# Attention-weighted feature statistics, then self-attention, cross-attention and an MLP

A Trainium2 kernel in raw Bass, and a series of changes to it. Each change is traced through the code, then its result is given.

The kernel handles eight batches in three parts. `layer0` normalises the input with attention-weighted means and second moments, `attention` makes sixteen runs (eight of self-attention, then eight of cross-attention), and `mlp` finishes. Each part gives every engine its own instruction stream, and ordering between engines comes from counting semaphores that DMAs and compute instructions raise on completion. Within a part the eight PSUM banks have fixed roles. In `attention`, bank `TB` is shared in turn by the transposed inputs that `turn_x` writes and the reciprocal softmax sums that `turn_sums` writes, and the scalar engine copies each out before the next write.

## The inputs

The reference program's inputs, by name, type and shape:

~~~text
x: float32 [8, 256, 512]
ctx_2048: float32 [8, 256, 512]
mask_Bx1x2048_bf1: bool [8, 1, 512]
mask_1x1xSxS2_fc1: float32 [1, 1, 256, 256]
mask_Bx1xSxS2_ff1: float32 [8, 1, 256, 256]
L0_xattn_Wq: float32 [256, 256]
L0_xattn_bq: float32 [256]
L0_xattn_Wk: float32 [256, 256]
L0_xattn_bk: float32 [256]
L0_xattn_Wv: float32 [256, 256]
L0_xattn_bv: float32 [256]
L1_xattn_ln1_s: float32 [512]
L1_xattn_ln1_b: float32 [512]
L1_xattn_w_qkv: float32 [512, 1536]
L1_xattn_b_qkv: float32 [1536]
L1_xattn_w_ao: float32 [512, 512]
L1_xattn_b_ao: float32 [512]
L1_xattn_ln2_s: float32 [512]
L1_xattn_ln2_b: float32 [512]
L1_xattn_w_q: float32 [512, 512]
L1_xattn_b_q: float32 [512]
L1_xattn_w_kv: float32 [512, 1024]
L1_xattn_b_kv: float32 [1024]
L1_xattn_w_co: float32 [512, 512]
L1_xattn_b_co: float32 [512]
L1_xattn_ln3_s: float32 [512]
L1_xattn_ln3_b: float32 [512]
L1_xattn_w1: float32 [512, 2048]
L1_xattn_b1: float32 [2048]
L1_xattn_w2: float32 [2048, 512]
L1_xattn_b2: float32 [512]
~~~

## The kernel

This version passes the check below. Parts that the changes do not touch are left out, as marked.

~~~python
from contextlib import ExitStack
import numpy as np
import concourse.bass as bass
from concourse import mybir
F32 = mybir.dt.float32
F32R = mybir.dt.float32r
U8 = mybir.dt.uint8
ALU = mybir.AluOpType
ACT = mybir.ActivationFunctionType
AX = mybir.AxisListType.X
P = 128
NB = 8
S = 256
D = 512
NH = 16
SB = S // P
DC = D // P
HG = 4
NG = NH // HG
QD = P // HG
HD0 = S // NH
HD1 = D // NH
FF = 4 * D
FC = FF // P
EPS = 1e-5
FAR = 1.0e30
OFF = 10000.0
NEVER = 3.0e38
DMA = 16
NEG_LO, IS_LOW, ONE_AT, FAR_AT, FAR_OFF = range(5)
class Count:
    def __init__(self, sem, per, before=0):
        self.sem, self.per, self.before = sem, per, before
    def at(self, batch, k):
        return batch * self.per + (self.before + k)
# ... lines 36 to 41 left out
    def __init__(self, sem):
        self.sem, self.n, self.base = sem, 0, 0
    def start(self, base):
        self.base, self.n = base, 0
    def after(self):
        self.n += 1
        return self.base + self.n
# ... lines 49 to 66 left out
def layer0(nc, d, g):
    GROUPS = NB * NG
    LAG = 12
    RING, PROBS, OUTS = 4, 4, 3
    FINISH = 5
    X, ident, row, moments, ps = g["X"], g["ident"], g["row"], g["moments"], g["ps"]
    SC, ST, VB, MB = 0, 4, 6, 7
# ... lines 74 to 87 left out
    with ExitStack() as ctx:
        def sb(name, shape, dt=F32):
            return ctx.enter_context(nc.sbuf_tensor(name, shape, dt))
        def sem(name):
            return g["whole"].enter_context(nc.semaphore("l0_" + name))
# ... lines 93 to 162 left out
        def taken(eng, name, n):
            eng.wait_ge(s_free, number[(name, n)] + 1)
        def made(eng, name, n):
            eng.wait_ge(s_item, number[(name, n)] + 1)
        def regrouped(n, k):
            return (n - k + OUTS) // OUTS * 6 * DMA
        def rows_of(n):
            return slice(QD * n, QD * (n + 1))
        with nc.Block() as block:
            @block.sync
            def _(eng):
                def load(b):
                    eng.dma_start(c_in[:, b % 2, :, :], d["ctx"][b].rearrange("(h p) t -> p h t", p=P)).then_inc(s_load[b % 2], DMA)
                    eng.dma_start(X[:, b, :, :], d["x"][b].rearrange("(h p) t -> p h t", p=P)).then_inc(s_load[b % 2], DMA)
                def regroup(n):
# ... lines 178 to 181 left out
                    for k in range(2):
                        head = HG * G + 2 * p + k
                        at = HD0 * (head % (NH // 2))
                        base = 2 * QD * k
                        eng.dma_start(d["sums0"][b % 2, head:head + 1, :], v_out[base + 2 * HD0:base + 2 * HD0 + 1, n % OUTS, :])\
                           .then_inc(s_re[n % OUTS], DMA)
                        for j, dst in enumerate((mean_in, second)):
                            eng.dma_start(dst[at:at + HD0, b % 2, G // 2, :], v_out[base + HD0 * j:base + HD0 * (j + 1), n % OUTS, :])\
                               .then_inc(s_re[n % OUTS], DMA)
                for dst, src in ((w0, d["w0"]), (b0, d["b0"]), (row, d["row"]), (ident, d["ident"]), (bv0, d["bv0"])):
                    eng.dma_start(dst[:], src).then_inc(s_set, DMA)
                load(0)
                eng.dma_start(m_in[:], d["mask0"].rearrange("b o t -> o b t").broadcast_to([P, NB, D])).then_inc(s_bits, DMA)
                load(1)
                for dst, src in ((g["gb"], d["gb"]), (g["b_feat"], d["b_feat"]), (g["b1"], d["b1"]),
                                 (g["w_self"], d["w_self"])):
                    eng.dma_start(dst[:], src).then_inc(s_big, DMA)
                def shares_in(b):
                    for k in range(OUTS):
                        eng.wait_ge(s_re[k], regrouped(2 * NG * (b + 1) - 1, k))
                    eng.dma_start(z[:], d["sums0"][b % 2].rearrange("h (a e) -> (h a) e", a=P // NH)).then_inc(s_z, DMA)
                def shares_out(b):
                    eng.wait_ge(s_rz, b + 1)
                    eng.dma_start(d["shares0"][b % 2].rearrange("h (a e) -> (h a) e", a=P // NH), z[:]).then_inc(s_rd, DMA)
                    if b:
                        eng.wait_ge(s_fin, FINISH * (b - 1) + 2)
                    eng.wait_ge(s_rd, (b + 1) * DMA)
                    for c in range(SB):
                        eng.dma_start(rz[:, c, :], d["shares0"][b % 2, NH // 2 * c:NH // 2 * (c + 1), None, :]
                                      .broadcast_to([NH // 2, HD0, D])).then_inc(s_rw, DMA)
                for w in range(2, GROUPS + 3):
                    n, b = w - 2, w // NG - 1
# ... lines 214 to 226 left out
            def _(eng):
                def item(name, n, parts=(0, 1)):
                    at = number[(name, n)]
                    if at and 0 in parts:
                        eng.wait_ge(s_free, at)
                    bank = ps[:, MB, :]
                    b, G = n // NG, n % NG
                    if name in "qk":
                        if G == 0 and 0 in parts:
                            eng.wait_ge(s_load[b % 2], 2 * DMA * (b // 2 + 1))
                        for c in parts:
                            src = X[:, b, c, :] if name == "q" else c_in[:, b % 2, c, :]
                            mm = eng.matmul(bank, (wq if name == "q" else wk)[:, c, P * G:P * (G + 1)], src,
                                            start=(c == 0), stop=(c == SB - 1))
                    elif name == "v":
                        if n % 2 == 0:
                            eng.wait_ge(s_load[n // 2 % 2], 2 * DMA * (n // 4 + 1))
                        for t in range(DC):
                            for c in range(SB):
                                mm = eng.matmul(bank[:, P * t:P * (t + 1)], c_in[:, n // 2 % 2, c, P * t:P * (t + 1)],
                                                wv[:, c, P * (n % 2):P * (n % 2 + 1)], start=(c == 0), stop=(c == SB - 1))
                    else:
                        eng.wait_ge(s_wide, n + 1)
                        eng.matmul(bank, ident_r[:], q2[:, n % 2, :], start=True, stop=False)
                        for j in range(DC):
                            mm = eng.matmul(bank[:, P * j:P * (j + 1)], wide[:, j, :], ident_r[:], start=False,
                                            stop=(j == DC - 1))
                    if 1 in parts:
                        mm.then_inc(s_item, 1)
                def scores(N, half):
                    n, j, p = N // 8, N % 4, N % 8 // 4
# ... lines 258 to 263 left out
                    if half:
                        mm.then_inc(s_score, 1)
                def turned(M, half):
                    n, c, p = M // 8, M % 4, M % 8 // 4
# ... lines 268 to 273 left out
                    if half:
                        mm.then_inc(s_st, 1)
                def weighted(M):
                    n, c, p = M // 8, M % 4, M % 8 // 4
                    b, G = n // NG, n % NG
                    if c == 0:
                        eng.wait_ge(s_sq, 2 * b + G // 2 + 1)
                        if 2 * n + p:
                            eng.wait_ge(s_vout, 2 * n + p)
                    eng.wait_ge(s_exp, M + 1)
                    for k in range(2):
                        mm = eng.matmul(ps[2 * QD * k:2 * QD * (k + 1), VB, :], v[:, c, HG * G + 2 * p + k, :],
                                        prob[:, M % PROBS, k, :], start=(c == 0), stop=(c == DC - 1))
                    mm.then_inc(s_pv, 1)
                eng.wait_ge(s_set, 5 * DMA)
                item("k", 0)
                item("q", 0)
                for w in range(GROUPS + 3):
                    for s in range(8):
                        N = 8 * w + s
                        M = N - LAG
                        if w < GROUPS:
                            if s == 0:
                                eng.wait_ge(s_k1, w + 1)
# ... lines 298 to 318 left out
            def _(eng):
# ... lines 320 to 339 left out
                def low_k(n):
                    taken(eng, "k", n)
                    eng.scalar_tensor_tensor(out=k2[:, n % RING, :], in0=raw_k[:], scalar=row[:, IS_LOW:IS_LOW + 1], in1=far[:],
                                             op0=ALU.mult, op1=ALU.add).then_inc(s_k2, 1)
# ... lines 344 to 348 left out
                def maxima(N):
                    n, j, p, at = N // 8, N % 4, N % 8 // 4, SC + 2 * (N % 2)
                    eng.wait_ge(s_score, N + 1)
                    eng.tensor_reduce(nmax[:, n % 2, j, 2 * p:2 * p + 2], ps[:, at:at + 2, :], AX, ALU.max,
                                      negate=True).then_inc(s_max, 1)
                def spread_maxima(n):
                    eng.wait_ge(s_max, 8 * n + 8)
# ... lines 356 to 363 left out
                def values(n):
                    b, hf = n // 2, n % 2
                    made(eng, "v", n)
                    if b:
                        eng.wait_ge(s_pv, 8 * (NG * (b - 1) + 2 * hf + 2))
                    half = slice(NH // 2 * hf, NH // 2 * (hf + 1))
                    eng.tensor_tensor(v[:, :, half, 0:HD0],
                                      ps[:, MB, :].rearrange("p (c h e) -> p c h e", c=DC, e=HD0),
                                      bv0[:, P * hf:P * (hf + 1)].rearrange("p (h e) -> p h e", e=HD0)[:, None, :, :]
                                      .broadcast_to([P, DC, NH // 2, HD0]), ALU.add).then_inc(s_free, 1)
                def masked_x(b, h):
                    if h == 0:
# ... lines 376 to 380 left out
                def squares_of_x(b, h):
                    eng.tensor_tensor_reduce(scrap[:], X[:, b, h, :], X[:, b, h, :], 1.0, 0.0,
                                             ALU.mult, ALU.add, sums[:, b, 1, h:h + 1]).then_inc(links.sem, 1)
                    eng.wait_ge(links.sem, links.after())
                def moments_of_x(b):
                    eng.reciprocal(cnt[:, b, 1:2], cnt[:, b, 0:1]).then_inc(links.sem, 1)
                    eng.wait_ge(links.sem, links.after())
                    eng.tensor_scalar(x_mean[:, b, :], sums[:, b, 0, :], cnt[:, b, 1:2], None, ALU.mult).then_inc(links.sem, 1)
                    eng.wait_ge(links.sem, links.after())
                    eng.tensor_scalar(x_var[:, b, :], sums[:, b, 1, :], cnt[:, b, 1:2], None, ALU.mult).then_inc(links.sem, 1)
                    eng.wait_ge(links.sem, links.after())
                    eng.tensor_tensor(sums[:, b, 2, :], x_mean[:, b, :], x_mean[:, b, :], ALU.mult).then_inc(links.sem, 1)
# ... lines 393 to 396 left out
                def shares(b):
                    eng.wait_ge(s_z, DMA * (b + 1))
                    eng.reciprocal(z[:], z[:]).then_inc(s_rz, 1)
                def positive_variance(b):
                    eng.wait_ge(s_fin, FINISH * b + 3)
                    eng.tensor_scalar(std_a[:], std_a[:], 0.0, None, ALU.max).then_inc(s_relu, 1)
                def normal_x(b):
                    eng.wait_ge(s_root, b + 1)
                    eng.reciprocal(x_var[:, b, :], x_var[:, b, :]).then_inc(links.sem, 1)
                    eng.wait_ge(links.sem, links.after())
                    for h in range(SB):
# ... lines 408 to 410 left out
                def last_mask(b, h):
                    eng.wait_ge(s_fin, FINISH * (b + 1))
                    eng.tensor_tensor(X[:, b, h, :], X[:, b, h, :], mask[:, b % 3, :], ALU.mult).then_inc(links.sem, 1)
                    eng.wait_ge(links.sem, links.after())
                    eng.bn_stats(six[:], X[:, b, h, :]).then_inc(links.sem, 1)
                    eng.wait_ge(links.sem, links.after())
                    eng.bn_aggr(two[:], six[:]).then_inc(links.sem, 1)
                    eng.wait_ge(links.sem, links.after())
                    eng.tensor_scalar(moments[:, b, h, :], two[:], 1.0, None, ALU.mult)
                eng.wait_ge(s_set, 5 * DMA)
                eng.tensor_scalar(b0[:, 0, :], b0[:, 0, :], float(HD0) ** -0.5, None, ALU.mult).then_inc(s_b0, 1)
                eng.memset(v[:, :, :, 2 * HD0:4 * HD0], 1.0).then_inc(s_ones, 1)
                eng.tensor_copy(ident_r[:], ident[:])
                eng.wait_ge(s_bits, DMA)
                masks(0)
                high_k(0)
                low_k(0)
                both_q(0)
                for w in range(GROUPS + 6):
# ... lines 430 to 465 left out
            def _(eng):
# ... lines 467 to 471 left out
                def take_q(n):
# ... lines 473 to 477 left out
                    G = n % NG
# ... lines 479 to 481 left out
                def second_q(n):
# ... lines 483 to 485 left out
                    eng.activation(q2[:, n % 2, :], raw_q[:], ACT.Identity, bias=row[:, ONE_AT:ONE_AT + 1],
                                   scale=row[:, IS_LOW:IS_LOW + 1]).then_inc(s_q2, 1)
                def take_turn(n):
                    made(eng, "turn", n)
                    if n >= 2:
                        eng.wait_ge(s_st, 8 * (n - 2) + 8)
                    eng.activation(q2m[:, n % 2, :], ps[:, MB, :], ACT.Copy).then_inc(s_free, 1)
                def take_values(n):
                    eng.wait_ge(s_pv, 4 * n + 4)
                    if n >= OUTS:
                        eng.wait_ge(s_re[n % OUTS], n // OUTS * 6 * DMA)
                    eng.activation(v_out[:, n % OUTS, :], ps[:, VB, :], ACT.Copy).then_inc(s_vout, 1)
                def mean_squared(b):
                    eng.wait_ge(s_fin, FINISH * b + 1)
                    eng.activation(std_a[:], mean_a[:], ACT.Square).then_inc(s_msq, 1)
                def roots(b):
                    eng.wait_ge(s_relu, b + 1)
                    eng.wait_ge(s_stat, b + 1)
                    eng.activation(std_a[:], std_a[:], ACT.Sqrt)
                    eng.activation(x_var[:, b, :], x_var[:, b, :], ACT.Sqrt).then_inc(s_root, 1)
# ... lines 506 to 508 left out
                for w in range(GROUPS + 6):
                    b = w // NG
                    for s in range(8):
                        M = 8 * w + s - LAG
# ... lines 513 to 527 left out
            def _(eng):
                def squares(n):
                    taken(eng, "v", n)
                    half = slice(NH // 2 * (n % 2), NH // 2 * (n % 2 + 1))
                    vv = v[:, :, half, 0:HD0]
                    eng.tensor_tensor(v[:, :, half, HD0:2 * HD0], vv, vv, ALU.mult).then_inc(s_sq, 1)
                def finish_shares(b, k):
                    if k == 0:
                        for k in range(OUTS):
                            eng.wait_ge(s_re[k], regrouped(2 * NG * b + 2 * NG - 1, k))
                        eng.wait_ge(s_rw, (b + 1) * SB * DMA)
                        eng.tensor_tensor(mean_a[:], mean_in[:, b % 2, :, :], rz[:], ALU.mult).then_inc(s_fin, 1)
                    else:
                        eng.tensor_tensor(second[:, b % 2, :, :], second[:, b % 2, :, :], rz[:], ALU.mult).then_inc(s_fin, 1)
                def finish_variance(b):
                    eng.wait_ge(s_msq, b + 1)
                    eng.wait_ge(s_fin, FINISH * b + 2)
                    eng.tensor_tensor(std_a[:], second[:, b % 2, :, :], std_a[:], ALU.subtract).then_inc(s_fin, 1)
# ... lines 546 to 562 left out
                    if w % NG == 0 and 0 < b < NB:
                        squares(2 * b)
                    if w % NG == 0 and 0 <= b - 2 < NB:
                        finish_x(b - 2, 0)
                        finish_x(b - 2, 1)
                    if w % NG == 2 and b < NB:
                        squares(2 * b + 1)
def attention(nc, d, g):
    STEPS, UNITS, RUNS = 16, 8, 2 * NB
    X, ident, moments, rstd, ps = g["X"], g["ident"], g["moments"], g["rstd"], g["ps"]
    SC, PT, OB, IB, TB = 0, 2, 4, 6, 7
    SCALE = float(HD1) ** -0.5
    AHEAD = [("q", 0), ("k", 0), ("v", 0), ("q", 1), ("k", 1)]
    def weights_of(run):
        w, wo = (g["w_self"], g["wo_self"]) if run < NB else (g["w_cross"], g["w_cross"][:, :, 3 * D:4 * D])
        return {"q": w[:, :, 0:D], "k": w[:, :, D:2 * D], "v": w[:, :, 2 * D:3 * D], "out": wo}
    def item_at(run, m):
        if m == 1 and run < RUNS:
            return ("v", 1, run)
        if m in (3, 5) and run:
            return ("out", m // 5, run - 1)
        at = {7: ("q", 0), 9: ("k", 0), 11: ("q", 1), 13: ("k", 1), 15: ("v", 0)}
        if m in at and run + 1 < RUNS:
            return at[m] + (run + 1,)
        return None
# ... lines 588 to 590 left out
    with ExitStack() as ctx:
        def sb(name, shape, dt=F32):
            return ctx.enter_context(nc.sbuf_tensor("at_" + name, shape, dt))
        def sem(name):
            return g["whole"].enter_context(nc.semaphore("at_" + name))
# ... lines 596 to 601 left out
        high = sb("high", [P, 2, 2, S], F32R)
        q_stack = sb("q_stack", [3 * QD, HG, NG, S], F32R)
        k_stack = sb("k_stack", [3 * QD, HG, NG, S], F32R)
        v = sb("v", [P, SB, D])
        t = sb("t", [P, 2, 2, S])
        nmax = sb("nmax", [P, 4, 2])
        prob = sb("prob", [P, 2, 2, S])
        probT = sb("probT", [P, 2, HG, SB, P])
        z = sb("z", [P, 2, SB, HG])
        rz = sb("rz", [P, SB, HG, QD])
        rz_wide = sb("rz_wide", [P, S])
        heads = sb("heads", [P, NG, S])
        part = sb("part", [P, D])
        six = sb("six", [P, 6])
        two = sb("two", [P, 2])
        s_rows = sem("rows")
        s_wo = sem("wo")
        s_w = sem("w")
        s_in = sem("in")
# ... lines 621 to 648 left out
        def made(eng, *x):
            eng.wait_ge(s_item, number[x] + 1)
        def taken(eng, *x):
            eng.wait_ge(s_free, number[x] + 1)
        def copied(eng, run, m):
            eng.wait_ge(s_cpv, 4 * run + m // 4 + 1)
            eng.wait_ge(s_cpa, 12 * run + m - m // 4)
        def stack(eng, run, name, n, parts):
# ... lines 657 to 659 left out
            for a in parts:
                src = ((high, low, high) if name == "q" else (high, high, low))[a]
                for h in range(HG):
                    eng.dma_start(dst[QD * a:QD * (a + 1), h, 2 * n:2 * n + 2, :].bitcast(F32),
                                  src[QD * h:QD * (h + 1), k, :, :].bitcast(F32)).then_inc(done, DMA)
        def stacked(eng, run, name, n):
            eng.wait_ge(s_stack[name, n], 2 * HG * DMA * (run + 1))
            eng.wait_ge(s_third[name, n], HG * DMA * (run + 1))
        with nc.Block() as block:
            @block.sync
# ... lines 670 to 689 left out
            def _(eng):
                def scores(run, m):
# ... lines 692 to 695 left out
                    for i in range(2):
                        mm = eng.matmul(ps[:, SC + p, S * i:S * (i + 1)], q_stack[:, 2 * p + i, T, P * j:P * (j + 1)],
                                        k_stack[:, 2 * p + i, T, :], start=True, stop=True)
                    mm.then_inc(s_score, 1)
                def turn(run, m):
                    if m >= 2:
# ... lines 702 to 704 left out
                    for i in range(2):
                        for c in range(SB):
                            k = SB * i + c
                            mm = eng.transpose(ps[:, PT + m % 2, P * k:P * (k + 1)], prob[:, m % 2, i, P * c:P * (c + 1)],
                                               ident[:])
                    mm.then_inc(s_turn, 1)
                def pv(run, u):
                    T, j = u // 2, u % 2
                    copied(eng, run, 2 * u + 1)
                    if u % 4 == 0:
                        taken(eng, "v", u // 4, run)
                    if j == 0 and (run or T >= 2):
                        eng.wait_ge(s_norm, NG * run + T - 1)
                    for c in range(SB):
                        for k in range(HG):
                            mm = eng.matmul(ps[QD * k:QD * (k + 1), OB + T % 2, P * j:P * (j + 1)],
                                            v[:, c, QD * (HG * T + k):QD * (HG * T + k + 1)], probT[:, u % 2, k, c, :],
                                            start=(c == 0), stop=(c == SB - 1))
                    mm.then_inc(s_pv, 1)
                def item(name, n, run, parts=(0, 1)):
                    at = number[name, n, run]
                    if 0 in parts and at:
                        eng.wait_ge(s_free, at)
                    bank = ps[:, IB, :]
                    w = weights_of(run)[name]
                    if (name, n) == ("q", 0) and 0 in parts:
                        eng.wait_ge(s_x, 2 * run + 2)
                        if run == NB:
                            eng.wait_ge(s_w, DMA)
                    if (name, n) == ("k", 0) and 0 in parts and run >= NB:
                        eng.wait_ge(s_ctx, DMA * (run - NB + 1))
                    src = xT if name == "q" or run < NB else ctxT
                    if name in "qk":
                        for T in parts:
                            for c in range(DC):
                                mm = eng.matmul(bank[:, S * T:S * (T + 1)], w[:, c, P * (2 * n + T):P * (2 * n + T + 1)],
                                                src[:, c, :], start=(c == 0), stop=(c == DC - 1))
                    elif name == "v":
                        for s in parts:
                            for c in range(DC):
                                mm = eng.matmul(bank[:, S * s:S * (s + 1)], src[:, c, P * s:P * (s + 1)],
                                                w[:, c, S * n:S * (n + 1)], start=(c == 0), stop=(c == DC - 1))
                    else:
                        if n == 0 and 0 in parts:
                            eng.wait_ge(s_norm, NG * (run + 1))
                            if run == 0:
                                eng.wait_ge(s_wo, DMA)
                        for T in range(NG // 2 * parts[0], NG // 2 * (parts[-1] + 1)):
                            mm = eng.matmul(bank, heads[:, T, P * n:P * (n + 1)], w[:, T, :], start=(T == 0), stop=(T == NG - 1))
                    if 1 in parts:
                        mm.then_inc(s_item, 1)
                def turn_x(run, n):
                    eng.wait_ge(s_xn, SB * (run + 1))
                    if n:
                        eng.wait_ge(s_x, 2 * run + 1)
                    for c in range(2):
                        for s in range(SB):
                            mm = eng.transpose(ps[:, TB, S * c + P * s:S * c + P * (s + 1)],
                                               xn[:, s, P * (2 * n + c):P * (2 * n + c + 1)], ident[:])
                    mm.then_inc(s_turned, 1)
                def turn_sums(run, T):
                    if T == 0 and run + 1 < RUNS:
                        eng.wait_ge(s_x, 2 * run + 4)
                    eng.wait_ge(s_rz, NG * run + T + 1)
                    if run or T:
                        eng.wait_ge(s_taken, NG * run + T)
                    for j in range(SB):
                        mm = eng.transpose(ps[:, TB, P * j:P * (j + 1)],
                                           rz[:, j, :, :].rearrange("p h e -> p (h e)"), ident[:])
                    mm.then_inc(s_sums, 1)
                turn_x(0, 0)
                turn_x(0, 1)
                for name, n in AHEAD[:4]:
                    item(name, n, 0)
                scores(0, 0)
                scores(0, 1)
                item(*AHEAD[4], 0)
                for run in range(RUNS):
                    for m in range(STEPS):
                        eng.wait_ge(s_exp, STEPS * run + m + 1)
                        if m + 2 < STEPS:
                            scores(run, m + 2)
                        elif run + 1 < RUNS:
                            scores(run + 1, m + 2 - STEPS)
                        turn(run, m)
                        if m % 2 == 0 and m:
                            pv(run, m // 2 - 1)
                        if m in (2, 3) and run + 1 < RUNS:
                            if m == 2 and run:
                                eng.wait_ge(s_taken, NG * run)
                            turn_x(run + 1, m - 2)
                        for part, step in enumerate((m + 1, m)):
                            if step % 2 and item_at(run, step):
                                item(*item_at(run, step), (part,))
                        if m % 4 == 1 and m > 1:
                            turn_sums(run, m // 4 - 1)
                    pv(run, UNITS - 1)
                    turn_sums(run, NG - 1)
                item("out", 0, RUNS - 1)
                item("out", 1, RUNS - 1)
            @block.vector
            def _(eng):
                links = Links(s_link)
                links.start(0)
                def mask_off(n):
                    eng.tensor_scalar(off[:], mask[:, n, :, :], -1.0, 1.0, ALU.mult, ALU.add).then_inc(s_off, 1)
                    eng.wait_ge(s_off, 2 * n + 1)
                    eng.tensor_scalar(off[:], off[:], OFF, None, ALU.mult).then_inc(s_off, 1)
                    eng.wait_ge(s_off, 2 * n + 2)
                def mask_of(run):
                    return 0 if run < NB else run - NB + 1
# ... lines 816 to 826 left out
                def variances(layer, n, first, last):
                    eng.tensor_scalar(rstd[:, layer, first:last, :], moments[:, first:last, :, 1], EPS, None, ALU.add)\
                       .then_inc(s_var, 1)
                def reciprocals(layer, n, first, last):
                    eng.wait_ge(s_root, n + 1)
                    eng.reciprocal(rstd[:, layer, first:last, :], rstd[:, layer, first:last, :]).then_inc(s_rstd, 1)
                    eng.wait_ge(s_rstd, n + 1)
                def layer_norm(run):
                    b = run % NB
                    for s in range(SB):
                        eng.tensor_scalar(xn[:, s, :], X[:, b, s, :], moments[:, b, s, 0:1],
                                          rstd[:, run // NB, b, s:s + 1], ALU.subtract, ALU.mult).then_inc(s_xn, 1)
                def high_parts(run, name, n):
                    k = 0 if name == "q" else 1
                    taken(eng, name, n, run)
                    eng.tensor_copy(high[:, k, :, :], low[:, k, :, :].bitcast(F32)).then_inc(s_hi, 1)
                def values(run, n):
                    made(eng, "v", n, run)
                    if run:
                        eng.wait_ge(s_pv, UNITS * (run - 1) + 4 * n + 4)
                    b_v = g["b_row"][:, 2 * (run // NB), S * n:S * (n + 1)]
                    eng.tensor_tensor(v[:, :, S * n:S * (n + 1)], ps[:, IB, :].rearrange("p (s e) -> p s e", s=SB),
                                      b_v[:, None, :].broadcast_to([P, SB, S]), ALU.add).then_inc(s_free, 1)
                def residual(run, s):
                    made(eng, "out", s, run)
# ... lines 852 to 867 left out
                for run in range(RUNS):
                    for m in range(STEPS):
# ... lines 870 to 872 left out
                        elif run + 1 < RUNS:
                            if m + 2 == STEPS and run + 1 >= NB:
                                eng.wait_ge(s_max, STEPS * (run + 1))
                                if run + 1 == NB:
                                    eng.wait_ge(s_in, NB * DMA)
                                mask_off(run + 1 - NB + 1)
                            maxima(run + 1, m + 2 - STEPS)
                        if m % 4 == 0:
                            eng.wait_ge(s_turn, STEPS * run + m + 1)
                            if run or u >= 2:
                                eng.wait_ge(s_pv, UNITS * run + u - 1)
                            eng.tensor_copy(probT[:, u % 2, 2 * (m % 2):2 * (m % 2) + 2, :, :]
                                            .rearrange("p h c q -> p (h c q)"), ps[:, PT + m % 2, :]).then_inc(s_cpv, 1)
                        if m % 4 == 3:
                            eng.wait_ge(s_exp, STEPS * run + m + 1)
                            if T or run:
                                eng.wait_ge(s_sums, NG * run + T)
                            eng.reciprocal(rz[:], z[:, T % 2, :, :][:, :, :, None].broadcast_to([P, SB, HG, QD])).then_inc(s_rz, 1)
                        if m == 0 and run + 1 < RUNS:
                            if run:
                                eng.wait_ge(s_turned, 2 * run + 2)
                            else:
                                eng.wait_ge(s_turned, 2)
                            layer_norm(run + 1)
                        if m == 1:
                            values(run, 1)
                        if m in (5, 7) and run:
# ... lines 900 to 905 left out
                            reciprocals(1, 1, 0, NB - 2)
                        if (run, m) == (NB + 1, 9):
                            variances(1, 2, NB - 2, NB)
                        if (run, m) == (NB + 1, 11):
                            reciprocals(1, 2, NB - 2, NB)
                        if m == 15 and run + 1 < RUNS:
                            values(run + 1, 0)
                        if (m % 4 == 2 and m > 2) or m == STEPS - 1:
                            G = NG - 1 if m == STEPS - 1 else T - 1
                            eng.wait_ge(s_taken, NG * run + G + 1)
                            eng.wait_ge(s_pv, UNITS * run + 2 * G + 2)
                            if G == 0 and run:
                                made(eng, "out", 1, run - 1)
                            eng.tensor_tensor(heads[:, G, :], ps[:, OB + G % 2, 0:S], rz_wide[:], ALU.mult).then_inc(s_norm, 1)
                        if m in (7, 9, 11, 13) and run + 1 < RUNS:
                            high_parts(run + 1, "kq"[m // 2 % 2], (m - 7) // 4)
                for s in range(SB):
                    residual(RUNS - 1, s)
                    keep_rows(eng, links, g, NB - 1, s, part[:], six, two)
            @block.scalar
            def _(eng):
                def probabilities(run, m):
                    T, j, p = m // 4, m // 2 % 2, m % 2
                    eng.wait_ge(s_max, STEPS * run + m + 1)
                    for i in range(2):
                        ins = eng.activation(prob[:, m % 2, i, :], t[:, p, i, :], ACT.Exp, scale=-1.0,
# ... lines 932 to 934 left out
                def take(name, n, run):
                    made(eng, name, n, run)
                    k, layer = 0 if name == "q" else 1, run // NB
                    if n:
                        stacked(eng, run, name, 0)
                    elif run:
                        stacked(eng, run - 1, name, 1)
                    for T in range(2):
                        ins = eng.activation(low[:, k, T, :].bitcast(F32), ps[:, IB, S * T:S * (T + 1)], ACT.Identity,
                                             bias=g["b_feat"][:, 2 * layer + k, 2 * n + T:2 * n + T + 1])
                    ins.then_inc(s_free, 1)
                def take_x(run, n):
                    eng.wait_ge(s_turned, 2 * run + n + 1)
                    gb = g["gb"][:, run // NB, :, :]
                    for c in range(2):
                        ins = eng.activation(xT[:, 2 * n + c, :], ps[:, TB, S * c:S * (c + 1)], ACT.Identity,
                                             bias=gb[:, 1, 2 * n + c:2 * n + c + 1], scale=gb[:, 0, 2 * n + c:2 * n + c + 1])
                    ins.then_inc(s_x, 1)
                def take_spread(run, T):
                    eng.wait_ge(s_sums, NG * run + T + 1)
                    if T or run:
                        eng.wait_ge(s_norm, NG * run + T)
                    eng.activation(rz_wide[:], ps[:, TB, 0:S], ACT.Copy).then_inc(s_taken, 1)
                def roots(layer, n, first, last):
                    eng.wait_ge(s_var, n + 1)
                    eng.activation(rstd[:, layer, first:last, :], rstd[:, layer, first:last, :], ACT.Sqrt).then_inc(s_root, 1)
                roots(0, 0, 0, NB)
                take_x(0, 0)
                take_x(0, 1)
# ... lines 964 to 968 left out
                for run in range(RUNS):
                    for m in range(STEPS):
                        u = m // 2
                        if run or m:
                            eng.wait_ge(s_turn, STEPS * run + m)
                        if m + 1 < STEPS:
                            probabilities(run, m + 1)
                        elif run + 1 < RUNS:
                            probabilities(run + 1, 0)
                        if m % 4:
                            eng.wait_ge(s_turn, STEPS * run + m + 1)
                            if run or u >= 2:
                                eng.wait_ge(s_pv, UNITS * run + u - 1)
                            eng.activation(probT[:, u % 2, 2 * (m % 2):2 * (m % 2) + 2, :, :]
                                           .rearrange("p h c q -> p (h c q)"), ps[:, PT + m % 2, :], ACT.Copy)\
                               .then_inc(s_cpa, 1)
                        if m % 4 == 1 and m > 1:
                            take_spread(run, m // 4 - 1)
                        if m in (2, 3) and run + 1 < RUNS:
                            take_x(run + 1, m - 2)
                        x = item_at(run, m)
                        if x and x[0] in "qk":
                            take(*x)
                        if (run, m) == (NB - 2, 9):
                            roots(1, 1, 0, NB - 2)
                        if (run, m) == (NB + 1, 9):
                            roots(1, 2, NB - 2, NB)
                    take_spread(run, NG - 1)
            @block.gpsimd
            def _(eng):
                for run in range(RUNS):
                    for n in range(2):
                        for k in range(2):
                            if run:
                                eng.wait_ge(s_score, STEPS * (run - 1) + 8 * n + 8)
                            eng.wait_ge(s_hi, 4 * run + 2 * n + k + 1)
                            eng.tensor_tensor(low[:, k, :, :], low[:, k, :, :].bitcast(F32), high[:, k, :, :].bitcast(F32),
                                              ALU.subtract).then_inc(s_lo, 1)
                            stack(eng, run, "qk"[k], n, (2,))
def roots_of_variances(eng, g, s_var, s_root, links):
    rstd = g["rstd"][:, 2, :, :]
    eng.tensor_scalar(rstd, g["moments"][:, :, :, 1], EPS, None, ALU.add).then_inc(s_var, 1)
    eng.wait_ge(s_root, 1)
    eng.reciprocal(rstd, rstd).then_inc(links.sem, 1)
    eng.wait_ge(links.sem, links.after())
def mlp(nc, d, g):
    X, ident, moments, rstd, ps = g["X"], g["ident"], g["moments"], g["rstd"][:, 2, :, :], g["ps"]
    NI = FC // 2
    RING = 2
    TURN = 3
    XB, HB, YB = 0, 2, 4
    with ExitStack() as ctx:
        def sb(name, shape, dt=F32):
            return ctx.enter_context(nc.sbuf_tensor("mlp_" + name, shape, dt))
        def sem(name):
            return g["whole"].enter_context(nc.semaphore("mlp_" + name))
# ... lines 1025 to 1055 left out
        def share1(w, n):
            return w[:, :, P * n:P * (n + 1)]
        def share2(w, n):
            return w[:, n, :]
        def share_in(k, n):
            w = w_in[k][:, n % 2, :]
            return w if k else w.rearrange("p (c m) -> p c m", c=DC)
        with nc.Block() as block:
            @block.tensor
            def _(eng):
                def turn(batch, n, first):
# ... lines 1067 to 1069 left out
                    for c in range(2):
                        for s in range(SB):
                            mm = eng.transpose(ps[:, XB + n, S * c + P * s:S * c + P * (s + 1)],
                                               xn[:, s, P * (2 * n + c):P * (2 * n + c + 1)], ident[:])
                    mm.then_inc(s_xt.sem, 1)
                def hidden(batch, n, first):
                    if first:
# ... lines 1077 to 1155 left out
            def _(eng):
                def layer_norm(batch):
                    for s in range(SB):
                        eng.tensor_scalar(xn[:, s, :], X[:, batch, s, :], moments[:, batch, s, 0:1],
                                          rstd[:, batch, s:s + 1], ALU.subtract, ALU.mult).then_inc(s_xn.sem, 1)
                def low_weights(n):
                    eng.wait_ge(s_w_hi, 2 * n + 1)
# ... lines 1163 to 1224 left out
def build(nc, d):
    with ExitStack() as ctx:
        g = {"whole": ctx}
        g["ps"] = ctx.enter_context(nc.psum_tensor("ps", [P, 8, 512], F32))
        def keep(until, name, shape):
            g[name] = until.enter_context(nc.sbuf_tensor(name, shape, F32))
        keep(ctx, "X", [P, NB, SB, D])
        keep(ctx, "moments", [P, NB, SB, 2])
        keep(ctx, "rstd", [P, 3, NB, SB])
        keep(ctx, "ident", [P, P])
        keep(ctx, "row", [P, 5])
        keep(ctx, "gb", [P, 3, 2, DC])
        keep(ctx, "b_feat", [P, 4, DC])
        keep(ctx, "b1", [P, FC])
        with ExitStack() as attentions:
            keep(attentions, "w_self", [P, DC, 3 * D])
            layer0(nc, d, g)
            keep(attentions, "b_row", [P, 4, D])
            keep(attentions, "wo_self", [P, DC, D])
            keep(attentions, "w_cross", [P, DC, 4 * D])
            attention(nc, d, g)
        mlp(nc, d, g)
def kernel(**inputs):
# ... lines 1248 to 1252 left out
    def rows_to_partitions(w):
        return w.reshape(w.shape[0] // P, P, -1).transpose(1, 0, 2)
    def by_partition(b):
        return b.reshape(-1, P).T
    def along_columns(b):
        return np.broadcast_to(b, (P, b.shape[0]))
    def twice(w):
        w = w.reshape(w.shape[0], NH, 1, HD0)
        return np.concatenate([w, w], 2).reshape(w.shape[0], D)
# ... lines 1262 to 1268 left out
    arrays = {
# ... lines 1270 to 1280 left out
        "w_cross": rows_to_partitions(np.concatenate([L1["w_q"], L1["w_kv"], L1["w_co"]], 1)),
        "w1": rows_to_partitions(L1["w1"]),
        "w2": rows_to_partitions(L1["w2"]),
        "gb": np.stack([np.stack([by_partition(L1[f"ln{n}_{k}"]) for k in "sb"], 1) for n in (1, 2, 3)], 1),
        "b_feat": np.stack([by_partition(b) for b in (L1["b_qkv"][0:D], L1["b_qkv"][D:2 * D], L1["b_q"], L1["b_kv"][0:D])], 1),
        "b_row": np.stack([along_columns(b) for b in (L1["b_qkv"][2 * D:], L1["b_ao"], L1["b_kv"][D:], L1["b_co"])], 1),
        "b2": along_columns(L1["b2"]),
        "b1": by_partition(L1["b1"]),
        "ident": np.eye(P, dtype=np.float32),
        "row": row,
    }
    arrays = {name: np.ascontiguousarray(x) for name, x in arrays.items()}
    nc = bacc.Bacc("TRN2", target_bir_lowering=False, num_devices=1)
    d = {name: nc.dram_tensor("in_" + name, x.shape, mybir.dt.from_np(x.dtype), kind="ExternalInput").ap()
         for name, x in arrays.items()}
    d["sums0"] = nc.dram_tensor("sums0", (2, NH, D), F32, kind="Internal").ap()
    d["shares0"] = nc.dram_tensor("shares0", (2, NH, D), F32, kind="Internal").ap()
    d["out"] = nc.dram_tensor("out", (NB, S, D), F32, kind="ExternalOutput").ap()
    build(nc, d)
# ... lines 1300 to 1302 left out
~~~

## The check

Each version is built for the chip and then run in the instruction-level simulator with its race detector on. The run must end, and the outputs must be finite and agree with the reference within bounds. A version can fail by a data race (a PSUM bank conflict among them), a semaphore race, a deadlock, NaN or inf, wrong values, a read of memory that it has not written, or a refusal by the build. The simulator fills memory that was never written with NaN and refuses most reads of bytes that still belong to an earlier tile.

## Change 1, to the kernel above

~~~diff
--- before.py
+++ after.py
@@ -791,7 +791,7 @@
                             pv(run, m // 2 - 1)
                         if m in (2, 3) and run + 1 < RUNS:
                             if m == 2 and run:
-                                eng.wait_ge(s_taken, NG * run)
+                                eng.wait_ge(s_taken, 2 * NG * run)
                             turn_x(run + 1, m - 2)
                         for part, step in enumerate((m + 1, m)):
                             if step % 2 and item_at(run, step):
~~~

In `attention`, the tensor engine's wait on `s_taken` before `turn_x` at step 2 of each later run is doubled to `2 * NG * run`. Two things are to be checked: whether `take_spread` has read bank `TB` before `turn_x` overwrites it, and whether `s_taken` can reach the awaited count from work that does not depend on the tensor engine passing this wait.

`s_taken` is raised once per `take_spread`, which the scalar engine calls for T = 0 to 3 in each run. With `NG` equal to 4, run 0 brings it to 4, and the fourth copy is the previous run's last read of bank `TB`. Any count of 4 * run or more therefore keeps `turn_x` behind that read, so the bank cannot be overwritten early.

In run 1 the changed wait asks for 8, and 4 have been made. The fifth increment is `take_spread(1, 0)`, which the scalar queue reaches at m = 5. Before it, at m = 2, comes `take_x(2, 0)`, which waits for `s_turned` at 2 * 2 + 0 + 1 = 5.

Two `turn_x` calls for run 0 and two for run 1 have raised `s_turned` to 4. The fifth is `turn_x(2, 0)`, which sits directly behind the tensor engine's wait for 8. The tensor engine waits for the scalar engine's copies and the scalar engine waits for that transpose, so both stop for good.

Verdict: it deadlocks.

Result: the version deadlocked.

~~~text
DeadlockException: Deadlock detected!
simulate(): machine quiescent with 12 timeline(s) still parked — deadlock:
  Core 0: PE waits for ACT, ACT waits for PE.
  The program has branches, so an instruction said to be still to come may never run.
  Core 0: PE is stuck at I-8770 (EventSemaphore, just before kernel.py:762): at_taken (Sem172) is 4 and must be >= 8. ACT I-16458 (Activation, kernel.py:957) would add 1, but comes 18 instructions after I-16433, where ACT is stuck; 59 more instructions would add to it.
  Core 0: ACT is stuck at I-16433 (Activation, kernel.py:950): at_turned (Sem147) is 4 and must be >= 5. PE I-8774 (Matmult, kernel.py:762) would add 1, but comes 4 instructions after I-8770, where PE is stuck; 27 more instructions would add to it.
[cut]
~~~

## Change 2, to the kernel above

This one passes the check and is taken as given; a later change starts from it.

~~~diff
--- before.py
+++ after.py
@@ -1232,6 +1232,7 @@
         keep(ctx, "moments", [P, NB, SB, 2])
         keep(ctx, "rstd", [P, 3, NB, SB])
         keep(ctx, "ident", [P, P])
+        keep(ctx, "sel", [HG, P])
         keep(ctx, "row", [P, 5])
         keep(ctx, "gb", [P, 3, 2, DC])
         keep(ctx, "b_feat", [P, 4, DC])
@@ -1287,6 +1288,7 @@
         "b2": along_columns(L1["b2"]),
         "b1": by_partition(L1["b1"]),
         "ident": np.eye(P, dtype=np.float32),
+        "sel": np.kron(np.eye(HG), np.ones((1, QD))).astype(np.float32),
         "row": row,
     }
     arrays = {name: np.ascontiguousarray(x) for name, x in arrays.items()}
~~~

## Change 3, on top of change 2

~~~diff
--- before.py
+++ after.py
@@ -188,7 +188,8 @@
                         for j, dst in enumerate((mean_in, second)):
                             eng.dma_start(dst[at:at + HD0, b % 2, G // 2, :], v_out[base + HD0 * j:base + HD0 * (j + 1), n % OUTS, :])\
                                .then_inc(s_re[n % OUTS], DMA)
-                for dst, src in ((w0, d["w0"]), (b0, d["b0"]), (row, d["row"]), (ident, d["ident"]), (bv0, d["bv0"])):
+                for dst, src in ((w0, d["w0"]), (b0, d["b0"]), (row, d["row"]), (ident, d["ident"]), (bv0, d["bv0"]),
+                                 (g["sel"], d["sel"])):
                     eng.dma_start(dst[:], src).then_inc(s_set, DMA)
                 load(0)
                 eng.dma_start(m_in[:], d["mask0"].rearrange("b o t -> o b t").broadcast_to([P, NB, D])).then_inc(s_bits, DMA)
@@ -285,7 +286,7 @@
                         mm = eng.matmul(ps[2 * QD * k:2 * QD * (k + 1), VB, :], v[:, c, HG * G + 2 * p + k, :],
                                         prob[:, M % PROBS, k, :], start=(c == 0), stop=(c == DC - 1))
                     mm.then_inc(s_pv, 1)
-                eng.wait_ge(s_set, 5 * DMA)
+                eng.wait_ge(s_set, 6 * DMA)
                 item("k", 0)
                 item("q", 0)
                 for w in range(GROUPS + 3):
@@ -417,7 +418,7 @@
                     eng.bn_aggr(two[:], six[:]).then_inc(links.sem, 1)
                     eng.wait_ge(links.sem, links.after())
                     eng.tensor_scalar(moments[:, b, h, :], two[:], 1.0, None, ALU.mult)
-                eng.wait_ge(s_set, 5 * DMA)
+                eng.wait_ge(s_set, 6 * DMA)
                 eng.tensor_scalar(b0[:, 0, :], b0[:, 0, :], float(HD0) ** -0.5, None, ALU.mult).then_inc(s_b0, 1)
                 eng.memset(v[:, :, :, 2 * HD0:4 * HD0], 1.0).then_inc(s_ones, 1)
                 eng.tensor_copy(ident_r[:], ident[:])
@@ -569,7 +570,7 @@
                         squares(2 * b + 1)
 def attention(nc, d, g):
     STEPS, UNITS, RUNS = 16, 8, 2 * NB
-    X, ident, moments, rstd, ps = g["X"], g["ident"], g["moments"], g["rstd"], g["ps"]
+    X, ident, sel, moments, rstd, ps = g["X"], g["ident"], g["sel"], g["moments"], g["rstd"], g["ps"]
     SC, PT, OB, IB, TB = 0, 2, 4, 6, 7
     SCALE = float(HD1) ** -0.5
     AHEAD = [("q", 0), ("k", 0), ("v", 0), ("q", 1), ("k", 1)]
@@ -608,7 +609,8 @@
         prob = sb("prob", [P, 2, 2, S])
         probT = sb("probT", [P, 2, HG, SB, P])
         z = sb("z", [P, 2, SB, HG])
-        rz = sb("rz", [P, SB, HG, QD])
+        rz = sb("rz", [P, SB * HG])
+        rzT = sb("rzT", [HG, S])
         rz_wide = sb("rz_wide", [P, S])
         heads = sb("heads", [P, NG, S])
         part = sb("part", [P, D])
@@ -767,11 +769,13 @@
                         eng.wait_ge(s_x, 2 * run + 4)
                     eng.wait_ge(s_rz, NG * run + T + 1)
                     if run or T:
-                        eng.wait_ge(s_taken, NG * run + T)
+                        eng.wait_ge(s_taken, 2 * (NG * run + T))
                     for j in range(SB):
-                        mm = eng.transpose(ps[:, TB, P * j:P * (j + 1)],
-                                           rz[:, j, :, :].rearrange("p h e -> p (h e)"), ident[:])
+                        mm = eng.transpose(ps[0:HG, TB, P * j:P * (j + 1)], rz[:, HG * j:HG * (j + 1)], ident[:])
                     mm.then_inc(s_sums, 1)
+                def spread_sums(run, T):
+                    eng.wait_ge(s_taken, 2 * (NG * run + T) + 1)
+                    eng.matmul(ps[:, TB, 0:S], sel[:], rzT[:], start=True, stop=True).then_inc(s_sums, 1)
                 turn_x(0, 0)
                 turn_x(0, 1)
                 for name, n in AHEAD[:4]:
@@ -797,9 +801,11 @@
                             if step % 2 and item_at(run, step):
                                 item(*item_at(run, step), (part,))
                         if m % 4 == 1 and m > 1:
-                            turn_sums(run, m // 4 - 1)
+                            spread_sums(run, m // 4 - 1)
+                        if m % 4 == 0 and m or m == STEPS - 1:
+                            turn_sums(run, (m - 1) // 4)
                     pv(run, UNITS - 1)
-                    turn_sums(run, NG - 1)
+                    spread_sums(run, NG - 1)
                 item("out", 0, RUNS - 1)
                 item("out", 1, RUNS - 1)
             @block.vector
@@ -886,8 +892,8 @@
                         if m % 4 == 3:
                             eng.wait_ge(s_exp, STEPS * run + m + 1)
                             if T or run:
-                                eng.wait_ge(s_sums, NG * run + T)
-                            eng.reciprocal(rz[:], z[:, T % 2, :, :][:, :, :, None].broadcast_to([P, SB, HG, QD])).then_inc(s_rz, 1)
+                                eng.wait_ge(s_sums, 2 * (NG * run + T) - 1)
+                            eng.reciprocal(rz[:], z[:, T % 2, :, :].rearrange("p j h -> p (j h)")).then_inc(s_rz, 1)
                         if m == 0 and run + 1 < RUNS:
                             if run:
                                 eng.wait_ge(s_turned, 2 * run + 2)
@@ -912,7 +918,7 @@
                             values(run + 1, 0)
                         if (m % 4 == 2 and m > 2) or m == STEPS - 1:
                             G = NG - 1 if m == STEPS - 1 else T - 1
-                            eng.wait_ge(s_taken, NG * run + G + 1)
+                            eng.wait_ge(s_taken, 2 * (NG * run + G) + 2)
                             eng.wait_ge(s_pv, UNITS * run + 2 * G + 2)
                             if G == 0 and run:
                                 made(eng, "out", 1, run - 1)
@@ -950,8 +956,11 @@
                         ins = eng.activation(xT[:, 2 * n + c, :], ps[:, TB, S * c:S * (c + 1)], ACT.Identity,
                                              bias=gb[:, 1, 2 * n + c:2 * n + c + 1], scale=gb[:, 0, 2 * n + c:2 * n + c + 1])
                     ins.then_inc(s_x, 1)
+                def take_sums(run, T):
+                    eng.wait_ge(s_sums, 2 * (NG * run + T) + 1)
+                    eng.activation(rzT[:], ps[0:HG, TB, 0:S], ACT.Copy).then_inc(s_taken, 1)
                 def take_spread(run, T):
-                    eng.wait_ge(s_sums, NG * run + T + 1)
+                    eng.wait_ge(s_sums, 2 * (NG * run + T) + 2)
                     if T or run:
                         eng.wait_ge(s_norm, NG * run + T)
                     eng.activation(rz_wide[:], ps[:, TB, 0:S], ACT.Copy).then_inc(s_taken, 1)
@@ -989,6 +998,8 @@
                         x = item_at(run, m)
                         if x and x[0] in "qk":
                             take(*x)
+                        if m % 4 == 0 and m or m == STEPS - 1:
+                            take_sums(run, (m - 1) // 4)
                         if (run, m) == (NB - 2, 9):
                             roots(1, 1, 0, NB - 2)
                         if (run, m) == (NB + 1, 9):
~~~

The reciprocal sums are now transposed in compact form into `rzT` and spread over partitions by a matmul with the newly loaded `sel`, so `s_sums` and `s_taken` count twice per group. Two things are to be checked: whether row h of `rzT` holds the head that row h of `sel` spreads, and whether each wait on `s_taken`, including the one before `turn_x`, protects bank `TB`.

`rz` is filled from `z[:, T % 2, :, :].rearrange("p j h -> p (j h)")`, so column HG * j + h is head h of query half j. `turn_sums` transposes each half into `ps[0:HG, TB, P * j:P * (j + 1)]`, and `take_sums` copies that, leaving head h in row h of `rzT`. Row h of `sel` is one in columns 32h to 32h + 31, so the matmul spreads head h over the 32 partitions where `pv` wrote it. Six transfers make 96, which both `s_set` waits demand.

The scalar engine alternates `take_sums` and `take_spread`. `turn_sums` waits for all 2 * (NG * run + T) earlier copies, `spread_sums` for one more, the copy that fills `rzT`.

Before `turn_x` the wait asks only `NG * run`. At m = 2, however, `pv(run, 0)` comes first, and `copied` needs `s_cpv` at 4 * run + 1. The vector engine makes that copy after its step-15 wait for `s_taken` at 2 * (4 * (run - 1) + 3) + 2 = 8 * run. The last `take_spread` has therefore finished reading `TB`.

Verdict: it passes the check.

Result: the version passed the check.

## Change 4, on top of change 3

~~~diff
--- before.py
+++ after.py
@@ -286,7 +286,7 @@
                         mm = eng.matmul(ps[2 * QD * k:2 * QD * (k + 1), VB, :], v[:, c, HG * G + 2 * p + k, :],
                                         prob[:, M % PROBS, k, :], start=(c == 0), stop=(c == DC - 1))
                     mm.then_inc(s_pv, 1)
-                eng.wait_ge(s_set, 6 * DMA)
+                eng.wait_ge(s_set, 5 * DMA)
                 item("k", 0)
                 item("q", 0)
                 for w in range(GROUPS + 3):
@@ -795,7 +795,7 @@
                             pv(run, m // 2 - 1)
                         if m in (2, 3) and run + 1 < RUNS:
                             if m == 2 and run:
-                                eng.wait_ge(s_taken, NG * run)
+                                eng.wait_ge(s_taken, 2 * NG * run)
                             turn_x(run + 1, m - 2)
                         for part, step in enumerate((m + 1, m)):
                             if step % 2 and item_at(run, step):
~~~

The tensor engine's `s_set` wait in `layer0` becomes `5 * DMA`, and its `s_taken` wait before `turn_x` becomes `2 * NG * run`. Two things are to be checked: whether every `s_set` transfer whose data the tensor engine reads, such as `w0`, has landed by that read, and whether `turn_x` writes bank `TB` only after the previous run's last `take_spread` has read it.

In the version it starts from, the setup loop issues six transfers, `w0`, `b0`, `row`, `ident`, `bv0` and `g["sel"]`, each adding 16 to `s_set`, 96 in all. The tensor engine's `eng.wait_ge(s_set, 5 * DMA)` passes at 80. The DMA page of the Trainium skill states that completion is not FIFO per issuing engine, so the increments that make 80 need not come from the first five.

`b0`, `row`, `ident`, `bv0` and `sel` alone give 5 * 16 = 80 while `w0` is still in flight. `item("k", 0)` follows, with its own wait on `s_load[0]` for `c_in` and `X`. More than one set of transfers can meet this wait, which is a semaphore race.

For bank `TB`, `take_sums` and `take_spread` add 2 * 4 = 8 to `s_taken` per run, and the previous run's last `take_spread` brings it to 8 * run. `2 * NG * run` is exactly that count, so this wait is sound; the `s_set` wait alone breaks the version.

Verdict: it fails with a semaphore race.

Result: the version failed with a semaphore race.

~~~text
SemaphoreRace: PE (I-622) waits for semaphore $100 l0_set >= 80, which can be met by SP (I-52) (incremented it to 16), SP (I-53) (incremented it to 32), SP (I-54) (incremented it to 48), SP (I-55) (incremented it to 64), SP (I-56) (incremented it to 80) and also by SP (I-53) (incremented it to 32), SP (I-54) (incremented it to 48), SP (I-55) (incremented it to 64), SP (I-56) (incremented it to 80), SP (I-57) (incremented it to 96): on hardware the wait may pass after either.
~~~
